# A change to a kernel

A Trainium2 kernel in raw Bass. Each change is traced through the code before it is run; then its result is given, and at the end why.

## The inputs

The reference program's inputs, by name, type and shape:

~~~text
L0_attn_X: float32 [8, 512, 256]
L0_attn_Wq: float32 [256, 1024]
L0_attn_Wk: float32 [256, 256]
L0_attn_Wv: float32 [256, 256]
L0_attn_Wpost: float32 [1024, 256]
L0_ffn_gate_w: float32 [64, 256]
L0_ffn_gate_bias: float32 [64]
L0_ffn_w_gate: float32 [64, 256, 128]
L0_ffn_w_up: float32 [64, 256, 128]
L0_ffn_w_down: float32 [64, 128, 256]
L1_attn_ln_g: float32 [256]
L1_attn_ln_b: float32 [256]
L1_attn_W_in: float32 [1024, 256]
L1_attn_W_x: float32 [96, 512]
L1_attn_W_dt: float32 [512, 64]
L1_attn_b_dt: float32 [512]
L1_attn_W_out: float32 [256, 512]
L1_attn_conv_w: float32 [512, 1, 4]
L1_attn_conv_b: float32 [512]
L1_attn_A_log: float32 [512, 16]
L1_attn_D_param: float32 [512]
L1_attn_alpha: float32 [1]
L1_ffn_W_in: float32 [2040, 256]
L1_ffn_b_in: float32 [2040]
L1_ffn_W_out: float32 [256, 2040]
~~~

## The kernel

This version passes the check below. Parts that the changes do not touch are left out, as marked.

~~~python
import concourse.bass as bass
from concourse import mybir
from contextlib import ExitStack
import itertools
import numpy as np
NB, SEQ, DM = 8, 512, 256
P = 128
TILES = SEQ // P
NT = NB * TILES
KC = DM // P
HEADS, GROUPS, HD = 16, 4, 64
HPG = HEADS // GROUPS
# ... lines 13 to 23 left out
TREES, DEPTH = 8, 7
# ... lines 25 to 34 left out
RING_S_ATT, RING_P, RING_STAT = 3, 4, 4
RING_W = 4
LAG_EXP, LAG_T, LAG_AV, LAG_RAN = 1, 2, 4, 5
PAIRS, PAIR_STEPS = HEADS // 2, 2 * TILES
# ... lines 39 to 54 left out
    def wait_ge(self, sem, value):
        if value > self.seen.get(sem.name, 0):
            self.engine.wait_ge(sem, value)
            self.seen[sem.name] = value
# ... lines 59 to 124 left out
ATT_STEPS = HEADS * TILES
EXP_LN_SET = 6
def in_order(E):
    def attention(b):
# ... lines 129 to 137 left out
        for n in range(ATT_STEPS + LAG_RAN):
# ... lines 139 to 347 left out
    at = [0]
    def beside(b, k, sides, ahead):
        at[0] = k
# ... lines 351 to 429 left out
def build_program(nc, X, Wq, Wk, Wv, Wpost, gateT, gate_bias, w_gate, w_up, w_down, ln_gb, WinT, WxT, WdtT,
# ... lines 431 to 456 left out
    Wk_sb = sb("Wk_sb", [P, KC, GROUPS * 2 * HD])
    Wv_sb = sb("Wv_sb", [P, KC, GROUPS * HD])
# ... lines 459 to 469 left out
    V_sb = sb("V_sb", [P, TILES, GROUPS * HD])
    Pr = sb("Pr", [P, RING_P, SEQ])
    PT = sb("PT", [P, RING_P, TILES, P])
    AT = sb("AT", [P, HEADS // 2, SEQ])
    negmax = sb("negmax", [P, RING_STAT])
    rowsum, rowrec, rowinv = sb("rowsum", [P, 2, PAIR_STEPS]), sb("rowrec", [P, PAIR_STEPS]), sb("rowinv", [P, PAIR_STEPS, HD])
# ... lines 476 to 487 left out
    at = [0]
# ... lines 489 to 525 left out
    masked = [Pr[:, 0, :], Pr[:, 1, :], Pr[:, 2, :], PT[:, 0, :, :].rearrange("p b c -> p (b c)")]
    dec_sb = PT[:, 1, :, :].rearrange("p b c -> p (b c)").bitcast(bf16).rearrange("p (a b) -> p a b", b=SEQ)
# ... lines 528 to 532 left out
    bank = [ctx.enter_context(nc.psum_tensor(f"bank{i}", [P, SEQ], fp32)) for i in range(8)]
    PROBT, AV, SIDE = 3, 4, 5
    PROJ = PROBT
# ... lines 536 to 559 left out
    (att_norm, att_tr, att_xT, att_vmm, att_v, att_kmm, att_qmm, att_k, att_q, att_scored, att_max, att_exp, att_inv,
     att_invmm, att_invbc, att_turned, att_pt, att_av, att_at, att_postmm, att_s) = (sem("att_" + n) for n in (
# ... lines 562 to 616 left out
    def att_place(n):
        return n // PAIR_STEPS, n % PAIR_STEPS // 2, n % 2
    block = ctx.enter_context(nc.Block())
    @block.sync
    def _(sp):
# ... lines 622 to 624 left out
        class Sync(Parts):
# ... lines 626 to 672 left out
            def tree_w(self, b, kind, r):
                place, use = r % RING_W, b * TREES + r
                w.wait_ge(att_scored, ATT_STEPS * attended(b))
                if place >= 2:
                    w.wait_ge(att_av, ATT_STEPS // 2 * attended(b))
# ... lines 678 to 680 left out
                for half in range(2):
                    lo = r * NODES + half * INNER
                    if kind == "in":
                        sp.dma_start(tree_in[place][half], ffn_WinT[:, lo:lo + P].rearrange("(c p) n -> p c n", p=P)).then_inc(tree_in_w[place], 16)
                    else:
                        sp.dma_start(tree_out[place][half], ffn_WoutT[lo:lo + P, :]).then_inc(tree_out_w[place], 16)
# ... lines 687 to 740 left out
    def _(act):
# ... lines 742 to 746 left out
        class Scalar(Parts):
# ... lines 748 to 754 left out
            def first_turn(self, b, c):
                w.wait_ge(first_tr, 2 * b + c + 1)
                w.wait_ge(first_logits, b - 1)
                act.copy(xT_first[b % 2][:, c, :], bank[SIDE][:, :]).then_inc(first_xT, 1)
            def first(self, b):
                w.wait_ge(first_logits, b + 1)
                act.activation(whole(scores[:, b * TILES:(b + 1) * TILES, :]), bank[SIDE][:, 0:TILES * EXPERTS], ACT.Sigmoid).then_inc(first_scores, 1)
            def ssm_weights(self):
                w.wait_ge(route_idx, PARTS)
                for dst, src in ((WinT_sb, WinT), (WxT_sb, WxT), (WoutT_sb, WoutT)):
                    act.dma_start(dst[:, :, :], src.rearrange("(c p) n -> p c n", p=P)).then_inc(w_ssm, 16)
                act.dma_start(WdtT_sb[:, :], WdtT).then_inc(w_ssm, 16)
            def table(self, t):
                t -= LAG_IDS
                if not 0 <= t < NT:
                    return
                hot = one_hot[:, t % RING_H, 1, :].bitcast(bf16)
                ids = [one_hot[:, t % RING_H, 2 + i, :].bitcast(bf16) for i in range(2)]
                w.wait_ge(tab_low, t + 1)
                w.wait_ge(tab_mm, t - RING_H + 1)
                act.activation(ids[0], hot, ACT.Identity, scale=tab_id).then_inc(tab_ids, 1)
                act.activation(ids[1], hot, ACT.Copy, scale=float(t)).then_inc(tab_ids, 1)
            def a_const(self):
                w.wait_ge(w_small, W_SMALL)
                act.activation(A_sb[:, :, :], A_sb[:, :, :], ACT.Exp).then_inc(a_exp, 1)
            def att_ready(self, b, half):
                xa, first = s_sb[:, b % 2], slice(b * TILES, (b + 1) * TILES)
                w.wait_ge(pool_rsqrt, 2 * (stats_first(b) + 1))
                w.wait_ge(x_att[b % 2], 16 * (b // 2 + 1))
                normalise(half, xa, xa, stats0[:, first, 1], stats0[:, first, 2]).then_inc(att_norm, 1)
            def cmb_norm(self, b, half):
                w.wait_ge(pool_rsqrt, 2 * (stats_x1(b) + 1))
                w.wait_ge(tree_tr, 2 * b)
                w.wait_ge(ssm_norm, 2 * b)
                normalise(half, xn1, x1[:, b % 2], lnm[:, b % 2, 1, :], lnm[:, b % 2, 4, :]).then_inc(x1_norm, 1)
            def ssm_norm(self, b, half):
                w.wait_ge(pool_rsqrt, 2 * (stats_ssm(b) + 1))
                w.wait_ge(x1_norm, 2 * (b + 1))
                if b == 0:
                    for i in range(2):
                        w.wait_ge(y_out[i], 16 * EXPERTS // 2)
                else:
                    w.wait_ge(ssm_outmm, TILES * (b - 1))
                normalise(half, z_sb[b % 2], xn1, lnm[:, b % 2, 3, :], lnm[:, b % 2, 5, :]).then_inc(ssm_norm, 1)
            def ssm_pre(self, b):
                w.wait_ge(ssm_gate, gated(b, CB))
                for half in range(2):
                    normalise(half, fin_sb, x1[:, b % 2], lnm[:, b % 2, 1, :], lnm[:, b % 2, 4, :]).then_inc(ssm_pre, 1)
            def att_begin(self, b):
                for c in range(KC):
                    w.wait_ge(att_tr, 2 * b + c + 1)
                    w.wait_ge(att_av, ATT_STEPS // 2 * b)
                    if b >= 2:
                        w.wait_ge(tree_proj, 2 * TREES * (b - 1))
                    act.copy(xaT[:, c, :], bank[2 + c][:, :]).then_inc(att_xT, 1)
            def att_v(self, b, i):
                if i % 2:
                    w.wait_ge(att_vmm, 2 * b + i // 2 + 1)
                    act.copy(V_sb[:, i - 1:i + 1, :].rearrange("p a b -> p (a b)"), bank[2 + i // 2][:, :]).then_inc(att_v, 1)
            def copy_k(self, b, g, bk):
                w.wait_ge(att_kmm, GROUPS * b + g + 1)
                w.wait_ge(att_scored, ATT_STEPS // GROUPS * (GROUPS * b + g - 1))
                act.activation(Kp[:, g % 2, :], bank[bk][:, :], ACT.Copy, scale=HD ** -0.5).then_inc(att_k, 1)
            def copy_q(self, b, p, bk):
                w.wait_ge(att_qmm, PAIRS * b + p + 1)
                w.wait_ge(att_scored, PAIR_STEPS * (PAIRS * b + p - 1))
                act.copy(Qp[:, p % 2, :], bank[bk][:, :]).then_inc(att_q, 1)
            def att_lead(self, b, j):
                if j == 0:
                    self.copy_k(b, 0, K_LEAD)
                else:
                    self.copy_q(b, 0, Q_LEAD)
            def att_step(self, b, n):
                m = n - LAG_EXP
                if 0 <= m < ATT_STEPS:
                    p, i, j = att_place(m)
                    place = b * ATT_STEPS + m
                    w.wait_ge(att_max, place + 1)
                    w.wait_ge(att_turned, place - RING_P + 1 if m >= RING_P else b * ATT_STEPS)
                    if m < RING_P and b >= 2:
                        w.wait_ge(tree_proj, 2 * TREES * (b - 1))
                    act.activation(Pr[:, m % RING_P, :], bank[m % RING_S_ATT][:, :], ACT.Exp, bias=negmax[:, m % RING_STAT:m % RING_STAT + 1],
                                   accum_out=rowsum[:, p % 2, 2 * i + j:2 * i + j + 1]).then_inc(att_exp, 1)
                p, at = n // PAIR_STEPS, n % PAIR_STEPS
                if at == 1 and p >= 1:
# ... lines 840 to 845 stand in the diff
                    act.copy(inv_bc[:, :], bank[PROJ][:, :]).then_inc(att_invbc, 1)
                if at == 4 and p + 1 < PAIRS:
# ... lines 848 to 859 stand in the diff
                    w.wait_ge(exp_wide, n + 1)
                    w.wait_ge(exp_hidden, n - 1)
                    w.wait_ge(weights_out, 16 * PARTS)
                    act.activation(sg[:, n % 2, :], bank[MB][:, 0:CAP], ACT.Tanh, scale=0.5).then_inc(exp_gated, 1)
                n -= LAG_NARROW - LAG_WIDEN
                if 0 <= n < EXPERTS:
                    w.wait_ge(exp_narrow, n + 1)
                    w.wait_ge(y_out[n % 2], 16 * (n // 2))
                    g, own = n // PER_GROUP, n % PER_GROUP
                    w.wait_ge(wy_in[g % 2], 16 * (g // 2 + 1))
                    for h in range(2):
                        ins = act.activation(ye[:, n % 2, h, :], bank[SIDE][:, h * DM:(h + 1) * DM], ACT.Identity, scale=wy[:, g % 2, own, h:h + 1])
                    ins.then_inc(exp_y, 1)
                    w.wait_ge(exp_y, n + 1)
                    act.dma_start(ybuf[n * CAP:(n + 1) * CAP, :].rearrange("(c p) d -> p c d", p=P), ye[:, n % 2, :, :]).then_inc(y_out[n % 2], 16)
            def cmb_silu(self, b):
                for i in range(TILES):
                    w.wait_ge(gathered[i], 16 * TOPK * (b + 1))
                act.activation(whole(acc_sb), whole(acc_sb), ACT.Silu).then_inc(cmb_silu, 1)
            def tree_begin(self, b):
                for c in range(KC):
                    w.wait_ge(tree_tr, 2 * b + c + 1)
                    w.wait_ge(att_postmm, TILES * attended(b))
                    w.wait_ge(tree_turn, 2 * b)
                    act.copy(xT1[:, c, :], bank[c][:, :]).then_inc(tree_xT, 1)
            def tree_b(self, b, r):
                if r >= TREES:
                    return
                for half, m in ((1, P), (0, INNER)):
                    k = 2 * (r % 2) + half
                    w.wait_ge(tree_logit, 2 * (b * TREES + r) + 2 - half)
                    if half == 0:
                        w.wait_ge(tree_dec, b * TREES + r + 1)
                    w.wait_ge(tree_mask, 2 * (b * TREES + r - 2) + half + 1 if r >= 2 else 2 * b * TREES)
                    act.activation(act_sb[0:m, k, :], bank[half][0:m, :], ACT.Silu,
                                   bias=ffn_b_sb[0:m, 2 * r + half:2 * r + half + 1]).then_inc(tree_act, 1)
            def tree_o(self, b):
                w.wait_ge(tree_proj, 2 * TREES * (b + 1))
                for c in range(KC):
                    act.copy(oT[:, c, :], bank[3 + c][:, :]).then_inc(tree_oT, 1)
            def tree_g(self, b):
                for j in range(2):
                    w.wait_ge(tree_turn, 2 * b + j + 1)
                    w.wait_ge(ssm_fin, 3 * TILES * b)
                    act.activation(g1[:, 2 * j:2 * j + 2, :].rearrange("p a b -> p (a b)"), bank[j][:, :], ACT.Silu).then_inc(tree_g1, 1)
            def ssm_scale(self, b, c):
                w.wait_ge(ssm_tr, 2 * b + c + 1)
                w.wait_ge(ssm_resmm, CB * (b - 1))
                act.activation(hT[:, b % 2, c, :], bank[SIDE][:, :], ACT.Identity, scale=ln_gb_sb[:, 0, c:c + 1],
                               bias=ln_gb_sb[:, 1, c:c + 1]).then_inc(ssm_h, 1)
            def ssm_tap(self, b, cb):
                w.wait_ge(ssm_in, CB * b + cb + 1)
                act.activation(xy[:, b % 2, cb, :], bank[SIDE][:, :], ACT.Identity, scale=chan_sb[:, cb, DCONV - 1:DCONV],
                               bias=chan_sb[:, cb, DCONV:DCONV + 1]).then_inc(ssm_tap, 1)
            def ssm_tanh(self, b, cb):
                w.wait_ge(ssm_conv, (DCONV - 1) * (CB * b + cb + 1))
                w.wait_ge(ssm_xs, CB * b + cb - 1)
                w.wait_ge(ssm_fin, 3 * TILES * (b - 1))
                act.activation(res_sb[:, cb % 2, :], xy[:, b % 2, cb, :], ACT.Tanh, scale=0.5).then_inc(ssm_tanh, 1)
            def ssm_half(self, b):
                w.wait_ge(ssm_xdmm, b + 1)
                w.wait_ge(ssm_dtmm, CB * b)
                w.wait_ge(bc_out, 16 * b)
                act.activation(xd[0:DTR + 2 * DS, :], bank[SIDE][0:DTR + 2 * DS, :], ACT.Copy, scale=SILU_HALF).then_inc(ssm_xd, 1)
            def ssm_abs(self, b, cb):
                w.wait_ge(ssm_dtmm, CB * b + cb + 1)
                w.wait_ge(ssm_input, scanned(b, cb))
                act.activation(u_sb[:, size_slot(b, cb), :], bank[SIDE][:, :], ACT.Abs, bias=chan_sb[:, cb, DCONV + 1:DCONV + 2]).then_inc(ssm_abs, 1)
                w.wait_ge(ssm_decay, scanned(b, cb))
                act.activation(dt_sb[:, size_slot(b, cb), :], bank[SIDE][:, :], ACT.Identity, bias=chan_sb[:, cb, DCONV + 1:DCONV + 2]).then_inc(ssm_raw, 1)
            def ssm_soft(self, b, part):
                places = [whole(u_sb[:, own, :]) for own, _ in size_runs(b, part)]
                w.wait_ge(ssm_abs, CB * b + sum(SIZE_PARTS[part]))
                for u in places:
                    ins = act.activation(u, u, ACT.Exp, scale=-1.0)
                ins.then_inc(ssm_soft, 1)
                w.wait_ge(ssm_soft, 2 * (len(SIZE_PARTS) * b + part) + 1)
                if part == 0:
                    act.add_instruction(mybir.InstLoadActFuncSet(name=nc.get_next_instruction_name(), engine=act.engine, act_func_set_id=EXP_LN_SET))
                for u in places:
# ... lines 940 to 976 left out
    def _(dve):
# ... lines 978 to 1008 left out
        class Vector(Parts):
# ... lines 1010 to 1029 left out
            def att_step(self, b, n):
                m = n - LAG_EXP
                if 0 <= m < ATT_STEPS:
                    w.wait_ge(att_scored, b * ATT_STEPS + m + 1)
                    dve.tensor_reduce(negmax[:, m % RING_STAT:m % RING_STAT + 1], bank[m % RING_S_ATT][:, :], AX.X, ALU.max, negate=True).then_inc(att_max, 1)
                p, at = n // PAIR_STEPS - 1, n % PAIR_STEPS
                if p < 0:
                    return
                use = PAIRS * b + p
                if at == 1:
                    w.wait_ge(att_exp, PAIR_STEPS * (use + 1))
                    w.wait_ge(att_inv, use)
                    dve.reciprocal(rowrec[:, :], rowsum[:, p % 2, :]).then_inc(att_rec, 1)
                if at == LAG_AV:
                    w.wait_ge(att_av, TILES * (use + 1))
                    w.wait_ge(att_invbc, use + 1)
# ... lines 1046 to 1261 left out
            def tree_b(self, b, r):
                if r < TREES:
                    w.wait_ge(tree_logit, 2 * (b * TREES + r) + 2)
                    w.wait_ge(tree_path, 2 * (b * TREES + r - 1) if r >= 2 else 2 * b * TREES)
                    w.wait_ge(att_av, ATT_STEPS // 2 * attended(b))
# ... lines 1267 to 1270 left out
            def mask(self, b, r, half):
# ... lines 1272 to 1275 left out
                w.wait_ge(att_turned, ATT_STEPS * attended(b))
                w.wait_ge(att_av, ATT_STEPS // 2 * attended(b))
# ... lines 1278 to 1397 left out
                pool.dma_start(x1[:, b % 2, own, :], X[b].rearrange("(t p) d -> p t d", p=P)[:, own, :], accum_op=ALU.add).then_inc(x_cmb[b % 2], 16)
            def cmb_rsqrt(self, b):
                rsqrt(stats_x1(b), *(lnm[:, b % 2, i, :] for i in (0, 1, 4)))
            def ssm_rsqrt(self, b):
                rsqrt(stats_ssm(b), *(lnm[:, b % 2, i, :] for i in (2, 3, 5)))
            def ssm_step(self, g):
                if g < NB * SCAN:
                    b, cb, _, load = ssm_place(g)
                    w.wait_ge(ssm_u, len(SIZE_PARTS) * b + PART_OF[cb] + 1)
                    w.wait_ge(b_in[load % RING_BC], 16 * (load // RING_BC + 1))
                    if g >= RING_S:
                        w.wait_ge(*summed(g - RING_S))
                    pool.tensor_tensor(st_sb[:, g % RING_S, :], u_sb[:, size_slot(b, cb), :], B_sb[:, load % RING_BC, :], ALU.mult).then_inc(ssm_input, 1)
                m = g - LAG_C
                if 0 <= m < NB * SCAN and c_by_pool(m):
                    v, load = st_sb[:, m % RING_S, :], ssm_place(m)[3]
                    w.wait_ge(ssm_scan, m + 1)
                    w.wait_ge(c_in[load % RING_BC], 16 * (load // RING_BC + 1))
                    pool.tensor_tensor(v, v, C_sb[:, load % RING_BC, :], ALU.mult).then_inc(ssm_c_pool, 1)
                m = g - LAG_SUM
                if 0 <= m < NB * SCAN and m % PAIR_CB == PAIR_CB - 1:
                    b, cb, _, _ = ssm_place(m)
                    first = (m - PAIR_CB + 1) % RING_S
                    w.wait_ge(ssm_c_pool, c_pool_before(m + 1))
                    w.wait_ge(ssm_c_dve, c_dve_before(m + 1))
                    w.wait_ge(ssm_base, CB * b + cb + 1)
                    if m >= CB:
                        w.wait_ge(*summed(m - CB))
                    pool.dma_start(whole(xy[:, b % 2, cb - PAIR_CB + 1:cb + 1, :]), whole(st_sb[:, first:first + PAIR_CB, :]),
                                   accum_op=ALU.add).then_inc(ssm_sum[cb // PAIR_CB], 16)
        in_order(Pool())
    @block.tensor
    def _(pe):
        w = Gate(pe)
        def turn(src, banks, done):
            w.wait_ge(pool_const, 2)
            for c in range(KC):
                for i in range(TILES):
                    ins = pe.transpose(bank[banks[c]][:, i * P:(i + 1) * P], src[:, i, c * P:(c + 1) * P], ident[:, :])
                ins.then_inc(done, 1)
        class Tensor(Parts):
            def first_turn(self, b, c):
                w.wait_ge(pool_const, 2)
                w.wait_ge(first_norm, b + 1)
                w.wait_ge(first_scores, b)
                w.wait_ge(first_xT, 2 * b + c)
                for i in range(TILES):
                    ins = pe.transpose(bank[SIDE][:, i * P:(i + 1) * P], xn_all[:, b * TILES + i, c * P:(c + 1) * P], ident[:, :])
                ins.then_inc(first_tr, 1)
            def first(self, b):
                w.wait_ge(first_xT, 2 * (b + 1))
                w.wait_ge(w_first, W_FIRST)
                for i in range(TILES):
                    for c in range(KC):
                        ins = pe.matmul(bank[SIDE][:, i * EXPERTS:(i + 1) * EXPERTS], xT_first[b % 2][:, c, i * P:(i + 1) * P], gw_sb[:, c, :],
                                        start=(c == 0), stop=(c == KC - 1))
                ins.then_inc(first_logits, 1)
            def att_begin(self, b):
                w.wait_ge(att_norm, 2 * (b + 1))
                w.wait_ge(att_s, TILES * b)
                w.wait_ge(pool_const, 2)
                for c in range(KC):
                    if b >= 2:
                        w.wait_ge(*((tree_oT, 2 * (b - 2) + 1) if c else (tree_mask, 2 * TREES * (b - 1))))
                    for i in range(TILES):
                        ins = pe.transpose(bank[2 + c][:, i * P:(i + 1) * P], s_sb[:, b % 2, i, c * P:(c + 1) * P], ident[:, :])
                    ins.then_inc(att_tr, 1)
            def att_v(self, b, i):
                bk = 2 + i // 2
                w.wait_ge(att_xT, 2 * (b + 1))
                w.wait_ge(w_att, W_ATT)
                for c in range(KC):
                    ins = pe.matmul(bank[bk][:, (i % 2) * DM:(i % 2 + 1) * DM], xaT[:, c, i * P:(i + 1) * P], Wv_sb[:, c, :],
                                    start=(c == 0), stop=(c == KC - 1))
                if i % 2:
                    ins.then_inc(att_vmm, 1)
            def product(self, weight, bk):
                for c in range(KC):
                    ins = pe.matmul(bank[bk][:, :], weight[:, c, :], xaT[:, c, :], start=(c == 0), stop=(c == KC - 1))
                return ins
# ... lines 1478 to 1489 stand in the diff
                w.wait_ge(att_exp, b * ATT_STEPS)
                if b >= 2:
                    w.wait_ge(tree_g1, 2 * (b - 1))
                if j == 0:
                    self.product(Wk_sb[:, :, 0:P], K_LEAD).then_inc(att_kmm, 1)
                else:
                    self.product(Wq_sb[:, :, 0:P], Q_LEAD).then_inc(att_qmm, 1)
            def score(self, b, n):
                for m in (n, n + 1):
                    p, i, j = att_place(m)
                    if m >= RING_S_ATT:
                        w.wait_ge(att_exp, b * ATT_STEPS + m - RING_S_ATT + 1)
                    else:
                        w.wait_ge(att_v, 2 * b + 1 if m < 2 else 2 * (b + 1))
                        w.wait_ge(att_exp, b * ATT_STEPS)
                        if b >= 2:
                            w.wait_ge(tree_g1, 2 * (b - 1))
                    w.wait_ge(att_q, PAIRS * b + p + 1)
                    w.wait_ge(att_k, GROUPS * b + p // 2 + 1)
                    own = slice(j * HD, (j + 1) * HD)
                    pe.matmul(bank[m % RING_S_ATT][:, :], Qp[own, p % 2, i * P:(i + 1) * P], Kp[own, p // 2 % 2, :], start=True, stop=True).then_inc(att_scored, 1)
            def turn_p(self, b, m):
                p, at = (m + LAG_T) // PAIR_STEPS, (m + LAG_T) % PAIR_STEPS
# ... lines 1513 to 1521 stand in the diff
            def values(self, b, m, chunks):
                p, i, _ = att_place(m)
                w.wait_ge(att_pt, b * ATT_STEPS + m + 2)
                w.wait_ge(att_at, PAIRS * b + p)
                if b >= 2:
                    w.wait_ge(tree_oT, 2 * (b - 1))
                g = p // 2
                for c in chunks:
                    for j in range(2):
                        ins = pe.matmul(bank[AV][j * HD:(j + 1) * HD, i * P:(i + 1) * P], V_sb[:, c, g * HD:(g + 1) * HD], PT[:, (m + j) % RING_P, c, :],
                                        start=(c == 0), stop=(c == TILES - 1))
                if c == TILES - 1:
                    ins.then_inc(att_av, 1)
            def spread(self, b, p):
# ... lines 1536 to 1547 stand in the diff
                    if self.other(b, p, at) and 0 <= n - LAG_AV < ATT_STEPS:
# ... lines 1549 to 1556 stand in the diff
                if at == 2 and p >= 1:
                    self.spread(b, p - 1)
                if at == 4 and p + 1 < PAIRS:
                    self.product_q(b, p + 1)
                if at == 6 and p + 1 < PAIRS and p % 2:
                    self.product_k(b, (p + 1) // 2)
                return self.has_other(p, at)
            def att_post(self, b, i):
                bk = 2 + i % 2
                w.wait_ge(att_at, HEADS // 2 * (b + 1))
                w.wait_ge(att_exp, ATT_STEPS * (b + 1))
                w.wait_ge(att_invbc, PAIRS * (b + 1))
                w.wait_ge(att_s, TILES * b + i - 1)
                for p in range(HEADS // 2):
                    ins = pe.matmul(bank[bk][:, 0:DM], AT[:, p, i * P:(i + 1) * P], Wpost_sb[:, p, :], start=(p == 0), stop=(p == HEADS // 2 - 1))
                ins.then_inc(att_postmm, 1)
            def route(self, part, j):
                if j != 5:
                    return
                sel_b = RT[4][:, part * ROUTE_TILES:(part + 1) * ROUTE_TILES, :].rearrange("p a b -> p (a b)")[:, 0:ROUTE_TILES * EXPERTS // 2].bitcast(bf16)
                w.wait_ge(route_sel, part + 1)
                w.wait_ge(dve_tri, 1)
                w.wait_ge(pool_const, 4)
                w.wait_ge(route_copied, 2 * part)
                for i, weight in enumerate((tri_sb, ones_sb)):
                    pe.matmul(bank[6 + i][:, :], weight[:, :], sel_b, start=True, stop=True).then_inc(route_pos, 1)
            def table(self, t):
                t -= LAG_SLOTS
                if t < 0:
                    return
                high = one_hot[:, t % RING_H, 0, :].bitcast(bf16)
                ids = one_hot[:, t % RING_H, 2:4, :].rearrange("p a b -> p (a b)").bitcast(bf16).rearrange("p (k e) -> p k e", k=2)
                w.wait_ge(route_copied, 2 * PARTS)
                w.wait_ge(tab_high, t + 1)
                w.wait_ge(tab_ids, 2 * (t + 1))
                pair = 2 * LOW
                for q in range(EXPERTS // 2):
                    g, j = q // 4, q % 4
                    ins = pe.matmul(bank[MA][j * pair:(j + 1) * pair, g * 2 * pair:(g + 1) * 2 * pair], high[:, q * pair:(q + 1) * pair],
                                    ids[:, :, q * pair:(q + 1) * pair], start=(t == 0 and g == 0), stop=(t == NT - 1),
                                    tile_position=(0, j * pair), skip_group_check=True)
                ins.then_inc(tab_mm, 1)
            def exp_step(self, n):
                if n < EXPERTS:
                    r = n % RING_X
                    w.wait_ge(xe_in[r], 32 * (n // RING_X + 1))
                    w.wait_ge(tab_step, 1)
                    w.wait_ge(exp_xT, n)
                    for c in range(KC):
                        for s in range(2):
                            ins = pe.transpose(bank[MA][:, c * CAP + s * P:c * CAP + (s + 1) * P], xe[:, r, s, c * P:(c + 1) * P], ident[:, :])
                    ins.then_inc(exp_turn, 1)
                n -= LAG_WIDEN
                if 0 <= n < EXPERTS:
                    r = n % RING_E
                    g, own = n // PER_GROUP, n % PER_GROUP
                    w.wait_ge(exp_xT, PER_GROUP * (g + 1))
                    w.wait_ge(route_copied, 2 * PARTS)
                    w.wait_ge(we_in[r], 48 * (n // RING_E + 1))
                    w.wait_ge(exp_hidden, n)
                    for j in range(2):
                        weight = we[:, r, j, :].rearrange("p (c i) -> p c i", c=KC)
                        for c in range(KC):
                            ins = pe.matmul(bank[MB][:, j * CAP:(j + 1) * CAP], weight[:, c, :], xeT[:, g % 2, c, own * CAP:(own + 1) * CAP], start=(c == 0), stop=(c == KC - 1))
                    ins.then_inc(exp_wide, 1)
                n -= LAG_NARROW - LAG_WIDEN
                if 0 <= n < EXPERTS:
                    r = n % RING_E
                    w.wait_ge(exp_hidden, n + 1)
                    w.wait_ge(first_scores, NB)
                    w.wait_ge(exp_y, n)
                    for s in range(2):
                        ins = pe.matmul(bank[SIDE][:, s * DM:(s + 1) * DM], he[:, n % 2, s * P:(s + 1) * P], we[:, r, 2, :], start=True, stop=True)
                    ins.then_inc(exp_narrow, 1)
            def tree_begin(self, b):
                w.wait_ge(x1_norm, 2 * (b + 1))
                w.wait_ge(att_exp, ATT_STEPS * attended(b))
                w.wait_ge(tree_g1, 2 * b)
                turn(xn1, (0, 1), tree_tr)
            def logits(self, b, r, half):
# ... lines 1637 to 1639 left out
                w.wait_ge(att_exp, ATT_STEPS * attended(b))
# ... lines 1641 to 1737 left out
def host_layout(d):
# ... lines 1739 to 1756 left out
    before = np.tril(np.ones((EG, EG), f), -1)
    place = np.arange(P)
    table_const = np.zeros((P, 2 * LOW + 3 + PER_GROUP), f)
    table_const[:, 0:LOW], table_const[:, LOW:2 * LOW] = np.arange(LOW), LOW * np.arange(HIGH)
    table_const[:, 2 * LOW] = place + 1
    table_const[place, 2 * LOW + 1 + place // HIGH % 2] = 1.0
    table_const[place, 2 * LOW + 3 + place // HIGH] = 1.0
# ... lines 1764 to 1784 left out
~~~

## The check

Each version is built for the chip and then run in the instruction-level simulator with its race detector on. The run must end, and the outputs must be finite and agree with the reference within bounds. A version can fail by a data race, a semaphore race, a deadlock, NaN or inf, wrong values, a read of memory that it has not written, or a refusal by the build. The simulator fills memory that was never written with NaN and refuses most reads of bytes that still belong to an earlier tile.

## Change 1, to the kernel above

~~~diff
--- before.py
+++ after.py
@@ -840,6 +840,12 @@
                     w.wait_ge(att_rec, PAIRS * b + p)
                     w.wait_ge(att_invmm, PAIRS * b + p - 1)
                     act.copy(rowinv[:, :, :], wide(rowrec[:, :], [[1, PAIR_STEPS], [0, HD]])).then_inc(att_inv, 1)
+                m = n - LAG_T
+                if 0 <= m < ATT_STEPS:
+                    place = b * ATT_STEPS + m
+                    w.wait_ge(att_turned, place + 1)
+                    w.wait_ge(att_av, (place - RING_P) // 2 + 1 if m >= RING_P else b * ATT_STEPS // 2)
+                    act.copy(PT[:, m % RING_P, :, :].rearrange("p a b -> p (a b)"), bank[PROBT][:, :]).then_inc(att_pt, 1)
                 if at == 2 and p >= 1:
                     w.wait_ge(att_invmm, PAIRS * b + p)
                     w.wait_ge(att_at, PAIRS * b + p - 1)
@@ -848,12 +854,6 @@
                     self.copy_q(b, p + 1, PROJ)
                 if at == 6 and p + 1 < PAIRS and p % 2:
                     self.copy_k(b, (p + 1) // 2, PROJ)
-                m = n - LAG_T
-                if 0 <= m < ATT_STEPS:
-                    place = b * ATT_STEPS + m
-                    w.wait_ge(att_turned, place + 1)
-                    w.wait_ge(att_av, (place - RING_P) // 2 + 1 if m >= RING_P else b * ATT_STEPS // 2)
-                    act.copy(PT[:, m % RING_P, :, :].rearrange("p a b -> p (a b)"), bank[PROBT][:, :]).then_inc(att_pt, 1)
             def exp_step(self, n):
                 n -= LAG_WIDEN
                 if 0 <= n < EXPERTS:
@@ -1478,12 +1478,12 @@
             def product_k(self, b, g):
                 w.wait_ge(att_q, PAIRS * b + 2 * g + 1)
                 w.wait_ge(att_invbc, PAIRS * b + 2 * g - 1)
-                w.wait_ge(att_pt, b * ATT_STEPS + PAIR_STEPS * (2 * g - 1) + 6 - LAG_T)
+                w.wait_ge(att_pt, b * ATT_STEPS + PAIR_STEPS * (2 * g - 1) + 7 - LAG_T)
                 self.product(Wk_sb[:, :, g * P:(g + 1) * P], PROJ).then_inc(att_kmm, 1)
             def product_q(self, b, p):
                 w.wait_ge(att_k, GROUPS * b + p // 2 + p % 2)
                 w.wait_ge(att_invbc, PAIRS * b + p - 1)
-                w.wait_ge(att_pt, b * ATT_STEPS + PAIR_STEPS * (p - 1) + 4 - LAG_T)
+                w.wait_ge(att_pt, b * ATT_STEPS + PAIR_STEPS * (p - 1) + 5 - LAG_T)
                 self.product(Wq_sb[:, :, p * P:(p + 1) * P], PROJ).then_inc(att_qmm, 1)
             def att_lead(self, b, j):
                 w.wait_ge(att_xT, 2 * (b + 1))
@@ -1513,9 +1513,9 @@
                 w.wait_ge(att_exp, b * ATT_STEPS + m + 1)
                 w.wait_ge(att_pt, b * ATT_STEPS + m)
                 w.wait_ge(att_v, 2 * (b + 1))
-                w.wait_ge(att_q, PAIRS * b + min(p + 1 + (at >= 4), PAIRS))
-                w.wait_ge(att_k, GROUPS * b + min(p + (at >= 6), PAIRS - 1) // 2 + 1)
-                w.wait_ge(att_invbc, PAIRS * b + (p - (at < 2) if p else 0))
+                w.wait_ge(att_q, PAIRS * b + min(p + 1 + (at > 4), PAIRS))
+                w.wait_ge(att_k, GROUPS * b + min(p + (at > 6), PAIRS - 1) // 2 + 1)
+                w.wait_ge(att_invbc, PAIRS * b + (p - (at <= 2) if p else 0))
                 for c in range(TILES):
                     ins = pe.transpose(bank[PROBT][:, c * P:(c + 1) * P], Pr[:, m % RING_P, c * P:(c + 1) * P], ident[:, :])
                 ins.then_inc(att_turned, 1)
@@ -1536,12 +1536,14 @@
                 w.wait_ge(att_inv, PAIRS * b + p + 1)
                 w.wait_ge(att_q, PAIRS * b + min(p + 2, PAIRS))
                 w.wait_ge(att_k, GROUPS * b + min(p + 1, PAIRS - 1) // 2 + 1)
-                w.wait_ge(att_pt, b * ATT_STEPS + PAIR_STEPS * (p + 1) + 2 - LAG_T)
+                w.wait_ge(att_pt, b * ATT_STEPS + min(PAIR_STEPS * (p + 1) + 3 - LAG_T, ATT_STEPS))
                 for i in range(TILES):
                     ins = pe.transpose(bank[PROJ][:, i * P:(i + 1) * P], whole(rowinv[:, 2 * i:2 * i + 2, :]), ident[:, :])
                 ins.then_inc(att_invmm, 1)
             def att_step(self, b, n):
                 p, at = n // PAIR_STEPS, n % PAIR_STEPS
+                if 0 <= n - LAG_T < ATT_STEPS:
+                    self.turn_p(b, n - LAG_T)
                 if n % 2 == 0:
                     if n < ATT_STEPS:
                         self.score(b, n)
@@ -1549,8 +1551,6 @@
                         self.values(b, n - LAG_AV, (0, 1))
                 elif 0 <= n - 1 - LAG_AV < ATT_STEPS:
                     self.values(b, n - 1 - LAG_AV, (2, 3) if self.has_other(p, at - 1) else (0, 1, 2, 3))
-                if 0 <= n - LAG_T < ATT_STEPS:
-                    self.turn_p(b, n - LAG_T)
             def has_other(self, p, at):
                 return at == 2 and p >= 1 or at == 4 and p + 1 < PAIRS or at == 6 and p + 1 < PAIRS and p % 2 == 1
             def other(self, b, p, at):
~~~

### Trace

1. Hunks in order:
   - Scalar `att_step` (first two hunks): the PT copy (bank `PROBT`=3 into `PT`, `att_pt`) moves ahead of the at==2 `inv_bc` copy, the at==4 `copy_q` and the at==6 `copy_k`.
   - `product_k` and `product_q`: the `att_pt` threshold rises by 1.
   - `turn_p`: at>=4, at>=6 and at<2 become at>4, at>6 and at<=2 for `att_q`, `att_k` and `att_invbc`.
   - `spread`: the `att_pt` threshold rises by 1, capped at ATT_STEPS.
   - Tensor `att_step`: `turn_p(n-2)` moves to the front of the step.

2. Constants: PAIR_STEPS=8, ATT_STEPS=64, PAIRS=8, LAG_T=2, LAG_AV=4. `PROJ = PROBT`, so transposed probabilities, spread and the products of `product_q` and `product_k` all share bank 3. Use b=0, since the thresholds only add offsets.

3. Does spread overwrite unread probabilities? At n=8p+2 TensorE now issues turn_p(8p), then `spread(b, p - 1)`. Its threshold is 8p+3-2=8p+1, meaning the PT copy of m=8p is done. For p=1 that is 9. Last trip: n=66, the argument is 7, 8*8+1=65 capped to 64. No turn happens at n=66, because m=64 is outside, so 64 is the full count; 65 would have been unreachable within the block.

4. Products: `product_q(b, p+1)` at n=8p+4 follows turn_p(8p+2). The threshold is 8p+5-2=8p+3, which covers it; for p=0 it is 3. `product_k` at n=8p+6, p odd, 2g-1=p, has threshold 8p+5, matching turn_p(8p+4); for p=1 it is 13. Both match exactly.

5. Does turn_p overwrite an uncopied product, or wait for one issued behind it?
   - at=2: invbc p-1 is asked, and spread(p-1) is still behind it in the queue. At at=3, p is asked, so the bank is read first.
   - at=4: q count p+1, which exists already. At at=5, p+2 is asked, after product_q.
   - at=6: k count p//2+1. At at=7 with p=1: (2)//2+1=2, after product_k(1).
   - n=64 and 65: p=8, q min(9,8)=8, k 7//2+1=4, invbc 7. All are reached.

6. Scalar order at n=8p+2: exp of 8p+1, PT copy of 8p, then wait `att_invmm` p. TensorE's spread waits for att_pt 8p+1, supplied before that Scalar wait, so the swap is what avoids a cycle. The same holds at at=4 and at=6.

7. PT slot reuse: copy m waits `att_av` (m-4)//2+1. For m=8p+2 this is 4p, meaning values(8p-2), issued at TensorE step 8p+3, before turn_p(8p+2) at 8p+4. For m=63 it is 30, values(58), issued at step 63. No cycle.

8. Can turn_p at the head of step n stall the scores that Scalar needs? It asks `att_exp` n-1 and att_pt n-2, both made in Scalar step n-1. Exp of m=n-2 needs the score of n-2, issued at step n-2 or n-3. PT copy n-3 needs values finished by step n-2. Vector's at==4 work needs values(8p-2) from step 8p+3 and `att_invbc`. At n=2, exp 1 and att_pt 0 suffice. The chain progresses, including n=67 and 68, which hold only values.

9. Moving turn_p earlier weakens what `att_turned` implies: values and scores of its step are now behind it. Waiters: exp overwrites only a Pr slot, which only the transpose reads. Vector `mask` also touches PT aliases, but it quotes both `att_turned` and `att_av`, at 64 and 32 per attended batch. The printed `tree_w` waits use `att_scored` and `att_av`, and those now imply no less. Which buffers `tree_in` places alias is left out.

10. `att_pt` no longer implies the same-step invbc, q or k copy. Its users are turn_p, the products, spread and values. Those writing bank 3 carry their own waits from among `att_invbc`, `att_q` and `att_k`. `att_post` writes bank 3 for odd i and waits invbc 8; Scalar reaches that at n=66, behind PT copy 63 at n=65. The Trainium skill's PSUM page says engines sharing a bank and quadrant must be semaphore-guarded by bank, and every bank 3 handoff here is.

11. Block boundaries: turn_p(0) still follows `att_v` 2(b+1). For b>=2, bank 3's `tree_oT` reader is waited in `att_begin`, and bank 4's inside `values`. Early exps wait `tree_proj` before later PT copies on the same Scalar queue. Gate only drops waits already met on its own engine, so their reordering is harmless.

12. No operand shape changes and each semaphore keeps one incrementing engine. The riskiest access is spread's write of bank 3 directly after turn_p(8p); the wait att_pt 8p+1 closes it, with the cap at the last pair. The forecast is a pass, with the remaining doubt in the elided lines.

Verdict before the run: it passes the check (chance of passing: 93 in 100).

### Result

The version passed the check. It also gave the right result on a Trainium2 chip.

## Why change 1 passed

A near version deadlocked:

~~~text
DeadlockException: Deadlock detected!
simulate(): machine quiescent with 29 timeline(s) still parked — deadlock:
  Core 0: PE waits for ACT, ACT waits for PE.
  Core 0: PE is stuck at I-19284 (Matmult, kernel.py:1541): att_pt (Sem138) is 64 and must be >= 65. ACT I-2012 (TensorCopy, kernel.py:848) would add 1, but comes 66 instructions after I-1919, where ACT is stuck; 447 more instructions would add to it.
  Core 0: ACT is stuck at I-1919 (EventSemaphore, just before kernel.py:852): att_invmm (Sem135) is 7 and must be >= 8. PE I-19287 (Matmult, kernel.py:1541) would add 1, but c
~~~

From that version to this one:

~~~diff
--- before.py
+++ after.py
@@ -1537,5 +1537,5 @@
                 w.wait_ge(att_q, PAIRS * b + min(p + 2, PAIRS))
                 w.wait_ge(att_k, GROUPS * b + min(p + 1, PAIRS - 1) // 2 + 1)
-                w.wait_ge(att_pt, b * ATT_STEPS + PAIR_STEPS * (p + 1) + 3 - LAG_T)
+                w.wait_ge(att_pt, b * ATT_STEPS + min(PAIR_STEPS * (p + 1) + 3 - LAG_T, ATT_STEPS))
                 for i in range(TILES):
                     ins = pe.transpose(bank[PROJ][:, i * P:(i + 1) * P], whole(rowinv[:, 2 * i:2 * i + 2, :]), ident[:, :])
~~~

After the change `spread` must wait for one more probability copy, because `turn_p` now runs ahead of it in the same TensorE step and both write bank 3.

At n=8p+2, `turn_p` fills bank 3 with m=8p. `spread(b, p - 1)` then waits for `att_pt` 8p+1, and Scalar makes that copy before its own wait on `att_invmm`. The last use breaks the pattern. At n=66, p=8, m=64 lies outside the range, so no turn and no copy exist. The formula gives 8*8+3-2=65, and `min(..., ATT_STEPS)` lowers it to 64, the count that copy m=63 reaches at n=65.

The near version lacks only that `min`. Its message shows TensorE stuck at the transpose in `spread` with `att_pt` 64 against 65, while Scalar is stuck with `att_invmm` 7 against 8. The first three transposes carry no increment, so I-19287, the fourth, is the one that would add it. The next `att_pt` increment comes 66 instructions after Scalar's stuck wait, so neither engine can move.

The deciding rule comes from the code and the message: a threshold must be reachable from increments that come before the waiter's own dependents. The simulator pass and the chip run are separate results, and both were right.

The trace in hindsight. The forecast was right. Step 3 decided it: it computed 65, saw that m=64 has no turn, and named the cap to 64. Step 6 gave the other half, the Scalar copy ahead of the `att_invmm` wait.

Step 8 is false in "n=67 and 68, which hold only values". TensorE issues the last `values` half at n=67 (67-5=62). At n=68, 68-4=64 is out of range, so it holds none; Vector's at==4 work falls there.

Step 9 is false in "a Pr slot, which only the transpose reads". `masked` also names `Pr` slots 0 to 2, and the early exps wait `tree_proj` for them.

Step 9 left the `tree_in` aliases open as left out. The pass shows no failure there.

To carry over. When work on a shared PSUM bank is reordered and a semaphore threshold rises by one, evaluate the threshold on the drain steps too, where the producer's range has ended, and compare it with the last count reachable before the waiter's partner blocks.
